# Order of the last value/gate evacuation and the first batch's second normalisation in the Scalar engine's program

A Trainium2 kernel in raw Bass, reviewed for correctness before it was run.

## The reference

~~~python
import numpy as np
import jax
import jax.numpy as jnp
def _softmax(x, axis=-1):
    return jax.nn.softmax(x, axis=axis)
def _gelu(x):
    return jax.nn.gelu(x, approximate=True)
def _silu(x):
    return jax.nn.silu(x)
def _sigmoid(x):
    return jax.nn.sigmoid(x)
def _layernorm(x, axis=-1, eps=1e-05):
    m = jnp.mean(x, axis=axis, keepdims=True)
    v = jnp.var(x, axis=axis, keepdims=True)
    return (x - m) / jnp.sqrt(v + eps)
def _scatter_add(tgt, idx, src, axis=0):
    return tgt.at[idx].add(src)
def _segment_sum(src, seg, n):
    return jax.ops.segment_sum(src, seg, n)
kernel_name = 'mk_decoder_postln_d1_seqx_r4_cb35d7'
def setup_inputs(seed: int=0):
    np.random.seed(seed)
    _w = jnp.asarray
    def _rec_inputs():
        import jax
        import jax.numpy as jnp
        _rk = jax.random.key(seed)
        x = -9.806e-05 + 1 * jax.random.normal(jax.random.fold_in(_rk, 1), (4, 1024, 256), jnp.float32)
        _lenS = 1024 - jax.random.randint(jax.random.fold_in(_rk, 7), (4,), 0, max(1, 1024 // 4) + 1, jnp.int32)
        _lenS2 = 64 - jax.random.randint(jax.random.fold_in(_rk, 8), (4,), 0, max(1, 64 // 4) + 1, jnp.int32)
        _ctx_1024P = jax.random.normal(jax.random.fold_in(_rk, 11), (4, 16, 256), jnp.float32)
        _ctx_1024c = jax.random.dirichlet(jax.random.fold_in(_rk, 511), 0.3 * jnp.ones((16,), jnp.float32), (4, 64))
        _ctx_1024t = jnp.einsum('bsk,bkd->bsd', _ctx_1024c, _ctx_1024P)
        _ctx_1024t = _ctx_1024t * jax.lax.rsqrt(jnp.mean(jnp.square(_ctx_1024t)) + 1e-12) * 0.953939
        ctx_1024 = -1.52775e-05 + 0.999936 * (_ctx_1024t + 0.3 * jax.random.normal(jax.random.fold_in(_rk, 611), (4, 64, 256), jnp.float32))
        return (x, ctx_1024)
    x, ctx_1024 = _rec_inputs()
    def _L0_attn_setup():
        import jax, jax.numpy as jnp
        import numpy as np
        LN_EPS = 1e-05
        def _forward(x, W_in, conv_w, conv_b, a_param, W_out, ln_w, ln_b):
            B, T, D = x.shape
            K = conv_w.shape[-1]
            proj = jnp.einsum('btd,ed->bte', x, W_in)
            gate, val = (proj[..., :D], proj[..., D:])
            g = jax.nn.sigmoid(gate)
            v = jax.lax.conv_general_dilated(val.transpose(0, 2, 1), conv_w, window_strides=(1,), padding=[(K // 2, K // 2)], feature_group_count=D, dimension_numbers=('NCH', 'OIH', 'NCH'))
            v = (v + conv_b[None, :, None]).transpose(0, 2, 1)
            a = jnp.tanh(a_param)
            gv = g * v
            def step(h, u):
                h = a * h + u
                return (h, h)
            h0 = jnp.zeros((B, D), dtype=x.dtype)
            _, y = jax.lax.scan(step, h0, gv.transpose(1, 0, 2))
            y = y.transpose(1, 0, 2)
            res = x + jnp.einsum('btd,ed->bte', y, W_out)
            mu = jnp.mean(res, axis=-1, keepdims=True)
            var = jnp.mean(jnp.square(res - mu), axis=-1, keepdims=True)
            return (res - mu) * jax.lax.rsqrt(var + LN_EPS) * ln_w + ln_b
        key = jax.random.key(seed)
        ks = jax.random.split(key, 6)
        B, T, D, K = (8, 512, 256, 5)
        x = jax.random.normal(ks[0], (B, T, D), dtype=jnp.float32)
        W_in = jax.random.normal(ks[1], (2 * D, D), dtype=jnp.float32) * (1.0 / np.sqrt(D))
        conv_w = jax.random.normal(ks[2], (D, 1, K), dtype=jnp.float32) * (1.0 / np.sqrt(K))
        conv_b = jax.random.normal(ks[3], (D,), dtype=jnp.float32) * 0.1
        a_param = jax.random.normal(ks[4], (D,), dtype=jnp.float32)
        W_out = jax.random.normal(ks[5], (D, D), dtype=jnp.float32) * (1.0 / np.sqrt(D))
        ln_w = jnp.ones((D,), dtype=jnp.float32)
        ln_b = jnp.zeros((D,), dtype=jnp.float32)
        return {'x': x, 'W_in': W_in, 'conv_w': conv_w, 'conv_b': conv_b, 'a_param': a_param, 'W_out': W_out, 'ln_w': ln_w, 'ln_b': ln_b}
    _L0_attn_all = _L0_attn_setup()
    _L0_attn_in = {k: v for k, v in _L0_attn_all.items() if k in ('W_in', 'conv_w', 'conv_b', 'a_param', 'W_out', 'ln_w', 'ln_b')}
    del _L0_attn_all
    def _L0_xattn_setup():
        import jax, jax.numpy as jnp
        import numpy as np
        D = 256
        NUM_ITERS = 3
        EPS = 1e-06
        SCALE = D ** (-0.5)
        def rmsnorm(x, w, eps=EPS):
            return x * jax.lax.rsqrt(jnp.mean(x * x, axis=-1, keepdims=True) + eps) * w
        def gru_cell(x, h, wih, whh, bih, bhh):
            gx = x @ wih.T + bih
            gh = h @ whh.T + bhh
            xr, xz, xn = jnp.split(gx, 3, axis=-1)
            hr, hz, hn = jnp.split(gh, 3, axis=-1)
            r = jax.nn.sigmoid(xr + hr)
            z = jax.nn.sigmoid(xz + hz)
            n = jnp.tanh(xn + r * hn)
            return (1.0 - z) * n + z * h
        key = jax.random.key(seed)
        ks = jax.random.split(key, 8)
        B, K, M, d = (8, 64, 1024, D)
        w_std = d ** (-0.5)
        return {'slots': jax.random.normal(ks[0], (B, K, d), jnp.float32), 'P': jax.random.normal(ks[1], (B, M, d), jnp.float32), 'Wq': jax.random.normal(ks[2], (d, d), jnp.float32) * w_std, 'Wk': jax.random.normal(ks[3], (d, d), jnp.float32) * w_std, 'Wv': jax.random.normal(ks[4], (d, d), jnp.float32) * w_std, 'gru_wih': jax.random.normal(ks[5], (3 * d, d), jnp.float32) * w_std, 'gru_whh': jax.random.normal(ks[6], (3 * d, d), jnp.float32) * w_std, 'gru_bih': jnp.zeros((3 * d,), jnp.float32), 'gru_bhh': jnp.zeros((3 * d,), jnp.float32), 'slot_norm_w': jnp.ones((d,), jnp.float32), 'input_norm_w': jnp.ones((d,), jnp.float32)}
    _L0_xattn_all = _L0_xattn_setup()
    _L0_xattn_in = {k: v for k, v in _L0_xattn_all.items() if k in ('Wq', 'Wk', 'Wv', 'gru_wih', 'gru_whh', 'gru_bih', 'gru_bhh', 'slot_norm_w', 'input_norm_w')}
    del _L0_xattn_all
    def _L0_ffn_setup():
        import jax, jax.numpy as jnp
        import numpy as np
        B, S, H, E = (2, 2048, 256, 8)
        SCALE = 0.5
        key = jax.random.key(seed)
        k1, k2 = jax.random.split(key)
        x = jax.random.normal(k1, (B, S, H), dtype=jnp.float32)
        gate_w = jax.random.normal(k2, (E, H), dtype=jnp.float32) * 0.02
        coeff = SCALE * (1.0 + 0.05 * jnp.arange(E, dtype=jnp.float32))
        expert_w = coeff[:, None, None] * jnp.eye(H, dtype=jnp.float32)
        return {'x': x, 'gate_w': gate_w, 'expert_w': expert_w}
    _L0_ffn_all = _L0_ffn_setup()
    _L0_ffn_in = {k: v for k, v in _L0_ffn_all.items() if k in ('gate_w', 'expert_w')}
    del _L0_ffn_all
    return {'x': x, 'ctx_1024': ctx_1024, 'L0_attn_W_in': _L0_attn_in['W_in'], 'L0_attn_conv_w': _L0_attn_in['conv_w'], 'L0_attn_conv_b': _L0_attn_in['conv_b'], 'L0_attn_a_param': _L0_attn_in['a_param'], 'L0_attn_W_out': _L0_attn_in['W_out'], 'L0_attn_ln_w': _L0_attn_in['ln_w'], 'L0_attn_ln_b': _L0_attn_in['ln_b'], 'L0_xattn_Wq': _L0_xattn_in['Wq'], 'L0_xattn_Wk': _L0_xattn_in['Wk'], 'L0_xattn_Wv': _L0_xattn_in['Wv'], 'L0_xattn_gru_wih': _L0_xattn_in['gru_wih'], 'L0_xattn_gru_whh': _L0_xattn_in['gru_whh'], 'L0_xattn_gru_bih': _L0_xattn_in['gru_bih'], 'L0_xattn_gru_bhh': _L0_xattn_in['gru_bhh'], 'L0_xattn_slot_norm_w': _L0_xattn_in['slot_norm_w'], 'L0_xattn_input_norm_w': _L0_xattn_in['input_norm_w'], 'L0_ffn_gate_w': _L0_ffn_in['gate_w'], 'L0_ffn_expert_w': _L0_ffn_in['expert_w']}
def reference(x, ctx_1024, L0_attn_W_in, L0_attn_conv_w, L0_attn_conv_b, L0_attn_a_param, L0_attn_W_out, L0_attn_ln_w, L0_attn_ln_b, L0_xattn_Wq, L0_xattn_Wk, L0_xattn_Wv, L0_xattn_gru_wih, L0_xattn_gru_whh, L0_xattn_gru_bih, L0_xattn_gru_bhh, L0_xattn_slot_norm_w, L0_xattn_input_norm_w, L0_ffn_gate_w, L0_ffn_expert_w):
    import jax
    import jax.numpy as jnp
    def _L0_attn_ref(x, W_in, conv_w, conv_b, a_param, W_out, ln_w, ln_b):
        import jax, jax.numpy as jnp
        import numpy as np
        LN_EPS = 1e-05
        def _forward(x, W_in, conv_w, conv_b, a_param, W_out, ln_w, ln_b):
            B, T, D = x.shape
            K = conv_w.shape[-1]
            proj = jnp.einsum('btd,ed->bte', x, W_in)
            gate, val = (proj[..., :D], proj[..., D:])
            g = jax.nn.sigmoid(gate)
            v = jax.lax.conv_general_dilated(val.transpose(0, 2, 1), conv_w, window_strides=(1,), padding=[(K // 2, K // 2)], feature_group_count=D, dimension_numbers=('NCH', 'OIH', 'NCH'))
            v = (v + conv_b[None, :, None]).transpose(0, 2, 1)
            a = jnp.tanh(a_param)
            gv = g * v
            def step(h, u):
                h = a * h + u
                return (h, h)
            h0 = jnp.zeros((B, D), dtype=x.dtype)
            _, y = jax.lax.scan(step, h0, gv.transpose(1, 0, 2))
            y = y.transpose(1, 0, 2)
            res = x + jnp.einsum('btd,ed->bte', y, W_out)
            mu = jnp.mean(res, axis=-1, keepdims=True)
            var = jnp.mean(jnp.square(res - mu), axis=-1, keepdims=True)
            return (res - mu) * jax.lax.rsqrt(var + LN_EPS) * ln_w + ln_b
        return _forward(x, W_in, conv_w, conv_b, a_param, W_out, ln_w, ln_b)
    def _L0_xattn_ref(slots, P, Wq, Wk, Wv, gru_wih, gru_whh, gru_bih, gru_bhh, slot_norm_w, input_norm_w):
        import jax, jax.numpy as jnp
        import numpy as np
        D = 256
        NUM_ITERS = 3
        EPS = 1e-06
        SCALE = D ** (-0.5)
        def rmsnorm(x, w, eps=EPS):
            return x * jax.lax.rsqrt(jnp.mean(x * x, axis=-1, keepdims=True) + eps) * w
        def gru_cell(x, h, wih, whh, bih, bhh):
            gx = x @ wih.T + bih
            gh = h @ whh.T + bhh
            xr, xz, xn = jnp.split(gx, 3, axis=-1)
            hr, hz, hn = jnp.split(gh, 3, axis=-1)
            r = jax.nn.sigmoid(xr + hr)
            z = jax.nn.sigmoid(xz + hz)
            n = jnp.tanh(xn + r * hn)
            return (1.0 - z) * n + z * h
        Pn = rmsnorm(P, input_norm_w)
        k_proj = Pn @ Wk.T
        v_proj = Pn @ Wv.T
        for _ in range(NUM_ITERS):
            sn = rmsnorm(slots, slot_norm_w)
            q_proj = sn @ Wq.T
            scores = jnp.einsum('bkd,bmd->bkm', q_proj, k_proj) * SCALE
            attn = jax.nn.softmax(scores, axis=-2)
            attn = attn / (jnp.sum(attn, axis=-1, keepdims=True) + EPS)
            updates = jnp.einsum('bkm,bmd->bkd', attn, v_proj)
            slots = gru_cell(updates, slots, gru_wih, gru_whh, gru_bih, gru_bhh)
        return slots
    def _L0_ffn_ref(x, gate_w, expert_w):
        import jax, jax.numpy as jnp
        import numpy as np
        B, S, H, E = (2, 2048, 256, 8)
        SCALE = 0.5
        scores = jnp.einsum('bsh,eh->bse', x, gate_w)
        chosen = jnp.argmax(scores, axis=-1)
        onehot = jax.nn.one_hot(chosen, gate_w.shape[0], dtype=x.dtype)
        expert_out = jnp.einsum('bsh,efh->bsef', x, expert_w)
        return x + jnp.einsum('bsef,bse->bsf', expert_out, onehot)
    x = _layernorm(x + _L0_attn_ref(x, L0_attn_W_in, L0_attn_conv_w, L0_attn_conv_b, L0_attn_a_param, L0_attn_W_out, L0_attn_ln_w, L0_attn_ln_b), axis=-1)
    x = _layernorm(x + _L0_xattn_ref(x, ctx_1024, L0_xattn_Wq, L0_xattn_Wk, L0_xattn_Wv, L0_xattn_gru_wih, L0_xattn_gru_whh, L0_xattn_gru_bih, L0_xattn_gru_bhh, L0_xattn_slot_norm_w, L0_xattn_input_norm_w), axis=-1)
    x = _layernorm(x + _L0_ffn_ref(x, L0_ffn_gate_w, L0_ffn_expert_w), axis=-1)
    return x
_drawn_inputs = setup_inputs
def setup_inputs(seed=0):
    import zlib
    import numpy as np
    out = dict(_drawn_inputs(seed))
    spreads = {'L0_attn_ln_w': (1.0, 0.2),
     'L0_attn_ln_b': (0.0, 0.1),
     'L0_xattn_gru_bih': (0.0, 0.1),
     'L0_xattn_gru_bhh': (0.0, 0.1),
     'L0_xattn_slot_norm_w': (1.0, 0.6),
     'L0_xattn_input_norm_w': (1.0, 0.2)}
    factors = {'L0_ffn_gate_w': 8.0}
    for name, (base, spread) in spreads.items():
        noise = np.random.default_rng([zlib.crc32(name.encode()), seed]).standard_normal(out[name].shape)
        drawn = base * np.exp(spread * noise) if base else spread * noise
        out[name] = jnp.asarray(drawn.astype(out[name].dtype))
    for name, factor in factors.items():
        out[name] = (out[name] * factor).astype(out[name].dtype)
    return out
~~~

## The kernel before

This version passed the check below.

Parts that the change does not touch are left out, as marked.

~~~python
from contextlib import ExitStack
import concourse.bass as bass
from concourse import mybir
ALU = mybir.AluOpType
ACT = mybir.ActivationFunctionType
F32 = mybir.dt.float32
F32R = mybir.dt.float32r
I32 = mybir.dt.int32
AX_X = mybir.AxisListType.X
P = 128
BANK = 512
EPS_LN = 1e-5
EPS_RMS = 1e-6
EPS_ATTN = 1e-6
B = 4
ITERS = 3
RSQRT_SEED = 0x5F3759DF
PASSES = ((0, 0), (1, 0), (0, 1))
def decoder_layer(nc, x, xT, ctxT, vecs, w_inT, w_outT, wq, wkT, wvT, wihT, whhT, gateT, expertT,
                  lnw, lnb, ident_in, order_in, out, x1_dram):
    TOK, D = x.shape
    M = ctxT.shape[1] // B
    T = TOK // B
    C = D // P
    J = T // BANK
    TJ = BANK // P
    NT = T // P
    G3 = wihT.shape[1]
    E = gateT.shape[1]
    K = 5
    HALO = K // 2
    V_CB, V_A, V_SN, V_IN, V_BIH, V_BHH = K, K + 1, K + 2, K + 3, K + 4, K + 7
    NV = K + 10
    STEPS = ITERS * B
    U = J * C
    SCALE = float(D) ** -0.5
    ROW = D + 2
    REGION = P + TOK
    NS = E + 1
    CW = P + NS
    NTL = TOK // P + E - 1
    TG = 3
    NG = NTL // TG
    SKIP = 65536
# ... lines 45 to 50 left out
    rows = nc.dram_tensor("sorted_rows", (E * REGION + P, ROW), F32, kind="Internal").ap()
    ew_dram = nc.dram_tensor("expert_plus", (D, E * D), F32, kind="Internal").ap()
# ... lines 53 to 58 left out
    with root:
        def space(stack, side=None):
            def sb(name, shape, dt=F32):
                return stack.enter_context(nc.sbuf_tensor(name, shape, dt, side=side))
            return sb
        def sem(name):
            return root.enter_context(nc.semaphore(name))
        sb = space(root)
        psum = root.enter_context(nc.psum_tensor("psum", [P, 8, BANK], F32))
# ... lines 68 to 96 left out
        RSQRT_OPS = 12
# ... lines 98 to 193 left out
        Z_B, XN_B, S_B = 2, 5, 6
        TURNS = (0, 4, 1)
        PAIRS = ITERS * 2
        QU = 2 * U
        NB = 2 * J
        LAST = PAIRS - 1
        UL = QU * LAST
        ew = full[:, :, 0:2, :].rearrange("p c b t -> p c (b t)")
        GROUPS = ((0, NT), (NT, NT), (2 * NT, NT), (3 * NT, TJ), (3 * NT + TJ, TJ))
        NGRP = len(GROUPS)
        BANK_OF = (6, 7, 6, 7, 6, 7, 6, 7, 6, 7, 6, 6, 7, 6, 7, 6, 7, 6, 7, 7, 6, 7, 6, 7, 7, 6, 7, 6, 7, 6, 4, 5)
        BEFORE = (None, None, 0, 1, 2, 3, 4, 5, 6, 7, 8, 10, None, 11, 12, 13, 14, 15, 16, 18, None, 19, 20, 21,
                  23, None, 24, 25, 26, 27, None, None)
        DEST_BEFORE = {12: 1, 20: 3, 25: 5}
        RANK_B = (7, 6, 6, 0, 0)
        RANK_AFTER = (9, 17, 22, None, 30)
        SOON = 3
        NSOON = 5 * TG
        NE = NSOON // TG
        NLAST = NTL - NSOON
# ... lines 214 to 307 left out
        HG = G3 // 2
        BM = B * M
        CT = C * T
        H_AT, L_AT = 2 * CT, 2 * CT
# ... lines 312 to 328 left out
        GB, VB, OB = 0, 2, 4
        TBS = (6, 7, 0, 1)
        TAPS = K - 1
        H2 = NT // 2
        WINDOWS = ((0, 1, 1, 0), (0, 2, 2, 1), (1, 2, 0, 2), (0, 1, 3, 0), (1, 2, 0, 3), (0, 1, 4, 0), (1, 2, 0, 4))
        FIRST = (0, 1, 3, 5)
        SECOND = (1, 2, 4, 6)
# ... lines 336 to 347 left out
        with nc.Block(no_gpsimd_drain=True) as block:
# ... lines 349 to 408 left out
                def load_x1(i):
                    b, cols = block_of(i)
                    if 2 <= i < 6:
                        sp.wait_ge(w_add, i - 1)
                    if i >= 6:
                        sp.wait_ge(w_mid, i - 5)
                    sp.dma_start(x1b[:, i % 2], x1_f[:, :, b, cols]).then_inc(x1_in3[i % 2], 16)
                sp.wait_ge(rc_set, 8)
                for c in range(C):
                    sp.dma_start(corner[:, c], corners(expertT, c), allow_slow_non_contiguous=True).then_inc(gw_in, 16)
                sp.dma_start(eyeg[:, :, P:P + E], chunks(gateT)).then_inc(gw_in, 16)
                sp.dma_start(ew_dram, expertT).then_inc(plus_out, 16)
                sp.wait_ge(plus_out, 16)
                sp.wait_ge(corner_set, 1)
                for c in range(C):
                    sp.dma_start(corners(ew_dram, c), corner[:, c], allow_slow_non_contiguous=True).then_inc(plus_out, 16)
                sp.wait_ge(ss_mm, NB * (PAIRS - 2))
                sp.wait_ge(ssum_done, NB * (PAIRS - 2))
                for i in range(2):
                    sp.wait_ge(x1_saved[i], 16 * NB)
                for i in range(NB + 2):
                    load_x1(i)
                sp.wait_ge(tile_mm, 2 * NT)
                sp.wait_ge(plus_out, 16 * (C + 1))
                sp.dma_start(ew, chunks(ew_dram)).then_inc(ew_in, 16)
                for i in range(NB + 2, 2 * NB):
                    load_x1(i)
                def row_of(i):
                    at = a_base[0:1, i:i + 1] if i < NSOON else t_base[0:1, i - NSOON:i - NSOON + 1]
                    return sp.value_load(at)
                def gather(i, at_row, signal):
                    sp.dma_start(gat[:, i % (4 * TG), :], rows[bass.ds(at_row, P), :]).then_inc(signal, 16)
                sp.wait_ge(base_set, 1)
                places = [row_of(i) for i in range(TG)]
                for g in range(SOON):
                    sp.wait_ge(row_out[g], 16 * GROUPS[g][1])
                for i in range(NSOON):
                    if i >= 4 * TG and i % TG == 0:
                        sp.wait_ge(turn_mm, i - 3 * TG)
                        sp.wait_ge(idx_done, i // TG - 3)
                    gather(i, places[i] if i < TG else row_of(i), gat_in[i // TG % 4])
                sp.wait_ge(base_set, 2)
                places = [row_of(NSOON + i) for i in range(TG)]
                for g in range(SOON, NGRP):
                    sp.wait_ge(row_out[g], 16 * GROUPS[g][1])
                for g in range(NE, NG):
                    sp.wait_ge(turn_mm, TG * (g - 3))
                    sp.wait_ge(idx_done, g - 3)
                    for t in range(TG):
                        i = TG * g + t
                        gather(i, places[t] if g == NE else row_of(i), gat_first[t] if g == NE else gat_in[g % 4])
                for r in range(4):
                    sp.wait_ge(out_saved[r], 16 * TG * len(range(r, NG, 4)))
            @block.scalar
            def _(act):
                def values(b, c):
                    n = C * b + c
                    if b > 0:
                        act.wait_ge(conv, TAPS * (n - C + 1))
                    for j in range(J):
                        act.wait_ge(val_mm, J * n + j + 1)
                        act.activation(val[:, c, HALO + j * BANK:HALO + (j + 1) * BANK],
                                       psum[:, VB + j, :], ACT.Copy).then_inc(val_ev, 1)
                    act.wait_ge(val_ev, J * n + J)
                    if b > 1:
                        act.wait_ge(scanned, n - 2 * C + 1)
                    act.activation(cvs[b % 2][:, c, :], val[:, c, 0:T], ACT.Identity, bias=col(c, V_CB),
                                   scale=col(c, 0)).then_inc(tap_act, 1)
                    if b > 1:
                        act.wait_ge(out_mm, NT * (b - 1))
                    for j in range(J):
                        act.wait_ge(gate_mm, J * n + j + 1)
                        act.activation(gates[:, b % 2, c, cols_of(j)], psum[:, GB + j, :],
                                       ACT.Sigmoid).then_inc(gate_ev, 1)
                def window(w):
                    lo, hi, n1, n2 = WINDOWS[w]
                    if w in (1, 2, 6):
                        act.preload_act_table_set("natural_log_exp_and_others")
                    if n1 > 0:
                        act.wait_ge(agg1, NT * n1)
                    if n2 > 0:
                        act.wait_ge(agg2, NT * n2)
                    act.activation(rss[:, lo:hi], mvs[:, lo:hi, :, 1], ACT.Ln, bias=epsc[:, 2:3]).then_inc(ln_act, 1)
                    act.wait_ge(ln_act, 2 * w + 1)
                    act.activation(rss[:, lo:hi], rss[:, lo:hi], ACT.Exp, scale=-0.5).then_inc(ln_act, 1)
                def first_rows(b, lo=0, hi=NT):
                    act.wait_ge(off1, b + 1)
                    for t in range(lo, hi):
                        act.activation(res[:, b % 2, t, :], res[:, b % 2, t, :], ACT.Identity,
                                       bias=nms[:, 0, t:t + 1], scale=rss[:, 0, t:t + 1]).then_inc(n1_done, 1)
                def second_rows(b, lo=0, hi=NT):
                    act.wait_ge(off2, b + 1)
                    for t in range(lo, hi):
                        act.activation(res[:, b % 2, t, :], res[:, b % 2, t, :], ACT.Identity,
                                       bias=nms[:, 1, t:t + 1], scale=rss[:, 1, t:t + 1]).then_inc(n2_done, 1)
                def row_roots(b):
                    act.wait_ge(ms_step, 2 * b + 2)
                    act.activation(rrs[:, b], rrs[:, b], ACT.Ln, bias=epsc[:, 0:1]).then_inc(rr_act, 1)
                    act.wait_ge(rr_act, 2 * b + 1)
                    act.activation(rrs[:, b], rrs[:, b], ACT.Exp, scale=-0.5).then_inc(rr_act, 1)
                def context_squares():
                    act.wait_ge(cx_in, 16)
                    act.activation(kT, cx, ACT.Square).then_inc(ctx_sq, 1)
                    act.wait_ge(consts_in, 80)
                    act.activation(neg[:], ident[:], ACT.Copy, scale=-1.0).then_inc(neg_set, 1)
                def context_scale():
                    act.wait_ge(kv_in, 32)
                    for w in (wk_r, wv_r):
                        for c in range(C):
                            act.activation(w[:, c, :], w[:, c, :], ACT.Copy, scale=col(c, V_IN)).then_inc(kv_scaled, 1)
                    act.wait_ge(ctx_ms, 1)
                    act.preload_act_table_set("natural_log_exp_and_others")
                    act.activation(crs, psum[:, TBS[1], 0:BM], ACT.Ln, bias=epsc[:, 0:1]).then_inc(ctx_act, 1)
                    act.wait_ge(ctx_act, 1)
                    act.activation(crs, crs, ACT.Exp, scale=-0.5).then_inc(ctx_act, 1)
                def keys_values():
                    for c in range(C):
                        act.wait_ge(k_mm, c + 1)
                        act.activation(kT[:, c, :], psum[:, TBS[c], 0:BM], ACT.Copy, scale=SCALE).then_inc(k_ev, 1)
                    for c in range(C):
                        act.wait_ge(v_mm, c + 1)
                        act.activation(v_sb[:, c].rearrange("p b m -> p (b m)"), psum[:, OB + c, 0:BM],
                                       ACT.Copy).then_inc(v_ev, 1)
                def folded():
                    for c in range(C):
                        act.wait_ge(fold_mm, c + 1)
                        act.activation(fold[:, c].rearrange("p b m -> p (b m)"), psum[:, TBS[c], 0:BM], ACT.Copy,
                                       scale=col(c, V_SN)).then_inc(fold_ev, 1)
                def free_part(n):
                    if n > 2:
                        act.wait_ge(vp_out[n % 3], 64 * (n // 3))
                def value_high(i):
                    act.wait_ge(vp_mm, i + 1)
                    free_part(high_part(i))
                    act.activation(value_parts[high_part(i) % 3][:], psum[:, value_bank(i), 0:HG],
                                   ACT.Copy).then_inc(vp_hi, 1)
                def value_low(i):
                    act.wait_ge(vp_sub, i + 1)
                    free_part(high_part(i) + 2)
                    act.activation(value_parts[(high_part(i) + 2) % 3][:], psum[:, value_bank(i), 0:HG],
                                   ACT.Copy).then_inc(vp_lo, 1)
                def new_slots(b, lo=0, hi=H2):
                    if b == B - 1:
                        act.wait_ge(add_done, NT * B)
                    for q in range(lo, hi):
                        i = H2 * b + q
                        tok_cols = slice(2 * q * P, 2 * (q + 1) * P)
                        turned = psum[:, turn_bank(i), :].rearrange("p (c n) -> p c n", c=C)
                        act.wait_ge(x1_T, 2 * i + 2)
                        act.activation(full[:, :, b, tok_cols], turned, ACT.Copy).then_inc(x1_ev, 1)
                        act.activation(slots[0][:, :, b, tok_cols], turned, ACT.Copy).then_inc(x1_hi, 1)
                def low_slots(b):
                    for q in range(H2):
                        i = H2 * b + q
                        tok_cols = slice(2 * q * P, 2 * (q + 1) * P)
                        act.wait_ge(x1_rest, i + 1)
                        act.activation(slots[1][:, :, b, tok_cols],
                                       psum[:, turn_bank(i), :].rearrange("p (c n) -> p c n", c=C),
                                       ACT.Copy).then_inc(x1_low, 1)
                def spread_roots(f, bank):
                    act.wait_ge(rr_mm, f + 1)
                    if f > 0:
                        act.wait_ge(attn_done, f)
                    act.activation(pair_banks(inv), psum[:, bank:bank + J, :], ACT.Copy).then_inc(rstd_done, 1)
                def first_exponentials():
                    act.wait_ge(topped, 2)
                    act.activation(sc[:], sc[:], ACT.Exp, bias=small[:, 1:2],
                                   accum_out=small[:, 2:3]).then_inc(exped, 1)
                def first_normaliser():
                    act.wait_ge(d_mm, 1)
                    act.activation(pair_banks(inv), psum[:, S_B:S_B + J, :], ACT.Ln, bias=epsc[:, 1:2]).then_inc(d_ln, 1)
                    act.wait_ge(d_ln, 1)
                    act.activation(inv[:], inv[:], ACT.Exp, scale=-1.0).then_inc(d_rd, 1)
                act.wait_ge(vec_in, 16)
                act.activation(acol[:], vec[:, :, V_A], ACT.Tanh).then_inc(consts_set, 1)
                act.wait_ge(consts_set, 10)
                values(0, 0)
                values(0, 1)
                context_squares()
                values(1, 0)
                values(1, 1)
                context_scale()
                window(0)
                keys_values()
                first_rows(0)
                folded()
                values(2, 0)
                values(2, 1)
                value_high(0)
                value_high(1)
                value_low(0)
                value_low(1)
                window(1)
                first_rows(1)
                row_roots(0)
                value_high(2)
                value_high(3)
                values(3, 0)
                value_low(2)
                value_low(3)
                second_rows(0)
                values(3, 1)
                window(2)
                new_slots(0)
                row_roots(1)
                low_slots(0)
                second_rows(1)
                window(3)
                first_rows(2)
                new_slots(1)
                spread_roots(0, OB)
                low_slots(1)
                window(4)
                first_exponentials()
                second_rows(2)
                row_roots(2)
                first_normaliser()
                window(5)
                act.preload_act_table_set("sigmoid_and_others")
                first_rows(B - 1, 0, TJ)
                def rms(f):
                    act.wait_ge(ss_mm, NB * (f - 1))
                    act.wait_ge(attn_done, f)
                    act.preload_act_table_set("natural_log_exp_and_others")
                    act.activation(pair_banks(inv), psum[:, S_B:S_B + J, :], ACT.Ln,
                                   bias=epsc[:, 0:1]).then_inc(ss_ln, 1)
                    act.wait_ge(ss_ln, f - 1)
                    act.activation(inv[:], inv[:], ACT.Exp, scale=-0.5).then_inc(rstd_done, 1)
                    act.preload_act_table_set("sigmoid_and_others")
                def exponentials(f):
                    act.wait_ge(topped, 2 * f + 2)
                    act.activation(sc[:], sc[:], ACT.Exp, bias=small[:, 1:2],
                                   accum_out=small[:, 2:3]).then_inc(exped, 1)
                def normaliser(f):
                    act.wait_ge(d_mm, f + 1)
                    act.preload_act_table_set("natural_log_exp_and_others")
                    act.activation(pair_banks(inv), psum[:, S_B:S_B + J, :], ACT.Ln,
                                   bias=epsc[:, 1:2]).then_inc(d_ln, 1)
                    act.wait_ge(d_ln, f + 1)
                    act.activation(inv[:], inv[:], ACT.Exp, scale=-1.0).then_inc(d_rd, 1)
                    act.preload_act_table_set("sigmoid_and_others")
                def r_gate(k, q):
                    c, u = q % C, QU * k + q
                    act.wait_ge(r_mm, u + 1)
                    if u > 2:
                        act.wait_ge(s_dve, u - 2)
                    act.activation(X(u), psum[:, r_bank(u), :], ACT.Sigmoid,
                                   bias=brz[:, c, 0:1]).then_inc(r_act, 1)
                def n_gate(k, q):
                    c, u = q % C, QU * k + q
                    act.wait_ge(t2_dve, u + 1)
                    act.activation(X(u), X(u), ACT.Tanh, bias=col(c, V_BIH + 2)).then_inc(n_act, 1)
                def z_gate(k, q):
                    c, u = q % C, QU * k + q
                    act.wait_ge(z_mm, u + 1)
                    if u > 2:
                        act.wait_ge(s_dve, u - 2)
                    act.activation(Z(u), psum[:, Z_B + u % 2, :], ACT.Sigmoid,
                                   bias=brz[:, c, 1:2]).then_inc(z_act, 1)
                def squares(k, m):
                    h, j = m // J, m % J
                    act.wait_ge(s_dve, QU * k + C * (m + 1))
                    act.wait_ge(ssum_done, NB * k + m)
                    act.activation(sqb[:], full[:, :, seq(k, h), blk(j)], ACT.Square).then_inc(sq_done, 1)
                def row(n):
                    act.wait_ge(score_ev, n + 1)
                    if n >= 3 * NT:
                        act.wait_ge(row_out[0], 16 * NT)
                    wide = psum[:, BANK_OF[n], 0:C * CW].rearrange("p (c w) -> p c w", c=C)[:, :, 0:P]
                    act.activation(rowb[:, row_slot(n), 0:D].rearrange("p (c w) -> p c w", c=C), wide, ACT.Identity,
                                   bias=scs[:, n, E:E + 1]).then_inc(row_ev, 1)
                def row_square(n):
                    act.wait_ge(row_ev, n + 1)
                    if n > 0:
                        act.wait_ge(sq_ev, n)
                    act.activation(junk[:], rowb[:, row_slot(n), 0:D], ACT.Square,
                                   accum_out=ssq[:, n:n + 1]).then_inc(sq_ev, 1)
                def copy_turned(i):
                    act.wait_ge(turn_mm, i + 1)
                    if i >= TG:
                        act.wait_ge(y_mm, i - TG + 1)
                    act.activation(wT[:, i % TG].rearrange("p c n -> p (c n)"), turned(i),
                                   ACT.Copy).then_inc(turn_ev, 1)
                def inverse(p):
                    r, t = part(p)
                    act.wait_ge(var_done, p + 1)
                    act.activation(rs3[:, r, t], mv3[:, r, t, 1], ACT.Ln).then_inc(ln_done, 1)
                    act.wait_ge(ln_done, p + 1)
                    act.activation(rs3[:, r, t], rs3[:, r, t], ACT.Exp, scale=-0.5).then_inc(rs_done, 1)
                def normalise(p):
                    r, tiles_of = part(p)
                    g = min(p, NG - 1)
                    act.wait_ge(nm_done, p + 1)
                    if 4 <= p < NG:
                        act.wait_ge(out_saved[g % 4], 16 * TG * (g // 4))
                    for t in range(tiles_of.start, tiles_of.stop):
                        i = TG * g + t
                        act.activation(og[:, i % (4 * TG), :], expert_out(i), ACT.Identity,
                                       bias=nm3[:, r, t:t + 1], scale=rs3[:, r, t:t + 1]).then_inc(out_ready, 1)
                        if g < NE and t < TG - 1 and TG * g + 6 + t < NSOON:
                            copy_turned(TG * g + 6 + t)
                act.wait_ge(bias_set, C)
                r_gate(0, 0)
                first_rows(B - 1, TJ, NT)
                new_slots(2, 0, H2 // 2)
                n_gate(0, 0)
                z_gate(0, 0)
                r_gate(0, 1)
                new_slots(2, H2 // 2, H2)
                window(6)
                row_roots(B - 1)
                act.preload_act_table_set("sigmoid_and_others")
                n_gate(0, 1)
                z_gate(0, 1)
                second_rows(B - 1, 0, TJ)
                r_gate(0, 2)
                second_rows(B - 1, TJ, NT)
                n_gate(0, 2)
                z_gate(0, 2)
                r_gate(0, 3)
                new_slots(B - 1, 0, H2 // 2)
                n_gate(0, 3)
                new_slots(B - 1, H2 // 2, H2)
                z_gate(0, 3)
                r_gate(0, 4)
                spread_roots(1, S_B)
                n_gate(0, 4)
                z_gate(0, 4)
                squares(0, 0)
                r_gate(0, 5)
                exponentials(1)
                n_gate(0, 5)
                z_gate(0, 5)
                squares(0, 1)
                r_gate(0, 6)
                n_gate(0, 6)
                normaliser(1)
                z_gate(0, 6)
                r_gate(0, 7)
                n_gate(0, 7)
                z_gate(0, 7)
                squares(0, 2)
                for k in range(1, LAST):
                    later = k + 2 < PAIRS
                    r_gate(k, 0)
                    n_gate(k, 0)
                    z_gate(k, 0)
                    squares(k - 1, 3)
                    r_gate(k, 1)
                    n_gate(k, 1)
                    z_gate(k, 1)
                    r_gate(k, 2)
                    rms(k + 1)
                    n_gate(k, 2)
                    z_gate(k, 2)
                    if later:
                        squares(k, 0)
                    r_gate(k, 3)
                    n_gate(k, 3)
                    z_gate(k, 3)
                    r_gate(k, 4)
                    exponentials(k + 1)
                    n_gate(k, 4)
                    z_gate(k, 4)
                    if later:
                        squares(k, 1)
                    r_gate(k, 5)
                    n_gate(k, 5)
                    z_gate(k, 5)
                    r_gate(k, 6)
                    normaliser(k + 1)
                    n_gate(k, 6)
                    z_gate(k, 6)
                    if later:
                        squares(k, 2)
                    r_gate(k, 7)
                    n_gate(k, 7)
                    if not later:
                        act.wait_ge(d_mm, PAIRS)
                        act.wait_ge(at_lo, 2 * PAIRS)
                        row(0)
                        row(1)
                    z_gate(k, 7)
                row_square(0)
                row_square(1)
                row(2)
                row_square(2)
                for q, (first, second, third, fourth) in enumerate((
                        (3, 4, 5, 6), (7, 8, 9, 10), (11, 12, 13, 14), (15, 16, 17, 18), (19, None, 20, 21),
                        (23, None, None, None), (None, None, 24, 25), (26, 27, None, None))):
                    r_gate(LAST, q)
                    if q == 5:
                        row(22)
                    if first is not None:
                        row(first)
                    if second is not None:
                        row(second)
                    if q == 5:
                        row_square(22)
                    if first is not None:
                        row_square(first)
                    n_gate(LAST, q)
# ... lines 811 to 2056 left out
_NAMES = ['x', 'xT', 'ctxT', 'vecs', 'w_inT', 'w_outT', 'wq', 'wkT', 'wvT', 'wihT', 'whhT', 'gateT', 'expertT',
          'lnw', 'lnb', 'ident', 'order']
def kernel(x, ctx_1024, L0_attn_W_in, L0_attn_conv_w, L0_attn_conv_b, L0_attn_a_param, L0_attn_W_out, L0_attn_ln_w,
# ... lines 2060 to 2076 left out
    arrays = {
# ... lines 2078 to 2085 left out
        'order': np.tile(np.arange(n_exp, 0, -1, dtype=np.float32), (128, 1)),
# ... lines 2087 to 2089 left out
    for name in _NAMES:
        a = np.ascontiguousarray(arrays[name])
        maps[f"in_{name}"] = a
        args.append(nc.dram_tensor(f"in_{name}", a.shape, mybir.dt.from_np(a.dtype), kind="ExternalInput").ap())
    out = nc.dram_tensor("out_0", rows.shape, mybir.dt.float32, kind="ExternalOutput").ap()
    x1 = nc.dram_tensor("x1_scratch", rows.shape, mybir.dt.float32, kind="Internal").ap()
# ... lines 2096 to 2099 left out
~~~

## The change

The Scalar engine's program for the projection and LayerNorm phase is reordered so that the value and gate evacuation of batch 3, chunk 1 directly follows the value-part copies. The row normalisation of batch 0 (`second_rows(0)`) moves behind it, just before `window(2)`. The last convolution tap and gates then become available earlier, the projection PSUM banks are released sooner, and the two sigmoid users sit closer together. No instruction or semaphore count changes.

~~~diff
--- before.py
+++ after.py
@@ -605,10 +605,10 @@
                 value_high(3)
                 values(3, 0)
                 value_low(2)
                 value_low(3)
+                values(3, 1)
                 second_rows(0)
-                values(3, 1)
                 window(2)
                 new_slots(0)
                 row_roots(1)
                 low_slots(0)
~~~

## The check

The check is the build for the chip, then a run in the instruction-level simulator with its race detector on. The run must end, and the outputs must be finite and agree with the reference within bounds. The ways it can end:

A. it passes
B. a data race: two accesses to the same memory (SBUF, PSUM or DRAM) that nothing orders, a PSUM bank conflict among them
C. a semaphore race: a wait that different increments can meet, or an increment or clear that is not ordered with a wait and can change what the wait sees
D. deadlock or hang: instructions wait on each other for ever, whether the build finds the cycle, the simulator stops, or the run times out
E. NaN or inf turns up in an output or on the way
F. wrong values: finite, but they differ from the reference by more than the check allows
G. a read of memory that was never written or still holds another tile's data, or an access out of bounds
H. the build refuses the kernel: no space, an operand or instruction that the hardware rules do not allow, or a check of the builder such as low-precision accumulation
I. the chip stops the program with an error

## The review, before the run

The sizes are C=2, J=2, NT=8, TAPS=4 and B=4. Only the Scalar program changes: `values(3, 1)` now precedes `second_rows(0)`. Every semaphore has the same number of increments. What can break is a wait cycle, or an ordering that the old sequence gave for free.

**Wait cycle.** `values(3, 1)` has n=7. It needs `conv` >= 24, `val_mm` >= 15 and 16, `scanned` >= 4, `out_mm` >= 16, and `gate_mm` >= 15 and 16. `values(3, 0)`, which already ran before `second_rows(0)`, needs `conv` >= 20, `scanned` >= 3 and the same `out_mm` >= 16. Batch 1's output projection needs both of its scans, so `scanned` >= 4 adds nothing. The new demands are the convolution of (2,1) and the projection of (3,1). The question is whether either needs `n2_done` from batch 0.

- Convolution (2,1) takes its first tap from `values(2, 1)`, which runs much earlier.
- Rewriting `nms[:, 1]` for batch 1 follows `window(2)`, which followed `values(3, 1)` in the passing version too. That rewrite therefore cannot stand ahead of convolution (2,1).
- The residual add of batch 2 reuses `res[:, 0]`, but it needs scan (2,1) and so comes after that convolution.
- Projection (3,1) uses the same batch input as (3,0). Its PSUM banks are released by `values(3, 0)`.
- The remaining doubt is the unseen TensorE order: are the batch 0 transposes, which wait for `n2_done`, queued ahead of projection (3,1)? `new_slots(0)` copies all four turned banks before `low_slots(0)` releases any, so four banks are held at once. `TBS = (6, 7, 0, 1)` includes gate banks 0 and 1, which are free only after the gates of (3,1) are evacuated. This points to projection first. An interleaving after the first two transposes cannot be excluded from the shown lines.

**Same-engine reuse of `rss[:, 1]`.** `second_rows(0)` reads `rss[:, 1, t:t + 1]` as its scale. `window(2)` is `(1, 2, 0, 2)`, so its `Ln` overwrites `rss[:, 1]`. Before, `values(3, 1)` stood between them, and its `act.wait_ge(val_ev, J * n + J)` waited on a later Scalar instruction. Now only the table preload and `agg2` >= 16 stand between, and `agg2` need not imply `n2_done`.

This is a write after a read on one strict FIFO engine. The earlier instruction takes its per-partition scale before the later one can write. The Trainium skill page on ScalarE also describes a table load as followed by a drain, if the preload issues one here. The code does guard a same-engine write after write (`sq_ev` around `junk`), so a strict detector is conceivable. This is the place of least trust.

**Checked and found safe**
- `rss[:, 1]` for batch 0 is written by `window(1)` and stays intact until `window(2)`. `off2` >= 1 still guards `second_rows(0)`.
- `nms[:, 1]`: `window(2)` still follows all eight reads in program order, so an `ln_act`-gated rewrite still comes after them.
- `val[:, 1]` is guarded by `conv` >= 24, which covers convolution (2,1).
- `cvs[1][:, 1]` was last used by n=3 and is guarded by `scanned` >= 4.
- `gates[:, 1, 1]` is guarded by `out_mm` >= 16.
- Consumers of `n2_done` see it later but with the same counts. Consumers of `val_ev`, `tap_act` and `gate_ev` see them earlier, after the same buffer guards.
- Activation tables: `Identity` has no table set of its own to demand. `window(2)` still preloads the log/exp set after the last `Sigmoid`.
- Numerics, shapes and dtypes are unchanged, and no value is computed from different inputs.

The visible dependencies close the cycle question except for the TensorE queue order. The `rss` overlap is ordered by an in-order engine.

A 0.67, B 0.16, C 0.01, D 0.13, E 0.005, F 0.01, G 0.005, H 0.005, I 0.005

Forecast: A.

## The result

The version failed with a data race.

~~~text
RaceCondition: Single-core race (core 0)
WRITE(rss) without proper synchronization with prior op READ(rss) which is Activation instruction #86, but this WRITE is only synchronized with Activation instructions through #82.
Prior Instruction I-656 : ACT Activation wait:S[off2]>=1 out=[dt.float32@res_set:[[4096, 128], [1, 256]]] in=[dt.float32@res_set:[[4096, 128], [1, 256]], dt.float32@nms_set+8:[[16, 128], [1, 1]], dt.float32@rss_set+8:[[16, 128], [1, 1]], 0] func=ActivationFunctionType.Identity  update:S[n2_done]++1
Current Instruction I-666 : ACT Activation wait:S[agg2]>=16 out=[dt.float32@rss_set+8:[[16, 128], [1, 8]]] in=[dt.float32@mvs_set+17:[[32, 128], [2, 8]], dt.float32@epsc_set+2:[[3, 128], [1, 1]], 1, 0] func=ActivationFunctionType.Ln  update:S[ln_act]++1
~~~

## The repair

A later version passed the same check. Against the failing version:

~~~diff
--- before.py
+++ after.py
@@ -602,18 +602,19 @@
                 first_rows(1)
                 row_roots(0)
                 value_high(2)
                 value_high(3)
                 values(3, 0)
                 value_low(2)
                 value_low(3)
                 values(3, 1)
                 second_rows(0)
+                act.wait_ge(n2_done, NT)
                 window(2)
                 new_slots(0)
                 row_roots(1)
                 low_slots(0)
                 second_rows(1)
                 window(3)
                 first_rows(2)
                 new_slots(1)
                 spread_roots(0, OB)
~~~

## Why

The fault is the adjacency that the change creates: `second_rows(0)` now stands directly before `window(2)`. Each of the eight activations in `second_rows(0)` reads `scale=rss[:, 1, t:t + 1]`. `WINDOWS[2]` is `(1, 2, 0, 2)`, so `window(2)` writes `rss[:, 1:2]`, which is the same eight columns, with its `Ln`. The only semaphore wait between the last of those reads and that `Ln` is `act.wait_ge(agg2, NT * n2)`, that is `agg2 >= 16`.

The tool message names exactly this pair. The read is at `rss_set+8`, one element, with wait `off2>=1`: row t = 0 of `second_rows(0)`. The write is at `rss_set+8`, eight elements, with `agg2>=16`.

The numbers in the message can be counted out. Count only activations, from 1, in the failing order:

- The opening `Tanh` is #1.
- Through `row_roots(0)` there are 71.
- `value_high(2)` and `value_high(3)` make 73, `values(3, 0)` makes 78, and `value_low(2)` and `value_low(3)` make 80.
- `values(3, 1)` is #81 to #85: two value copies, the first tap, two sigmoids.
- `second_rows(0)` is #86 to #93.

So #86 is its first row, as the tool says. #82 is the second value copy of `values(3, 1)`. It carries the sixteenth increment of `val_ev`, and `act.wait_ge(val_ev, J * n + J)` with n = 7 waits for 16. This is the last wait by which the engine learned of its own completions before `window(2)`. Neither `off2` nor `agg2` carried anything later. The other seven rows, #87 to #93, are equally uncovered; the message names only the first.

In the passing order `second_rows(0)` was #81 to #88 and the value copies of `values(3, 1)` were #89 and #90. The same `val_ev >= 16` wait then proved completion through #90, which covers all eight reads. That wait was written to order the value copies before the first tap. It also ordered the reads of `rss[:, 1]` before their overwrite, and the move took that away.

The repair adds one line, `act.wait_ge(n2_done, NT)`, between the two calls. In the printed code only `second_rows` increments `n2_done`, once per row, and `second_rows(1)` comes later. The value 8 is therefore reached only when #93 has completed. The `Ln` is then ordered after every read, and the `Exp` follows through `ln_act`. The wait is on earlier instructions of the same engine, so it adds no cycle of its own.

This cures the missing order and does not merely silence the check. The repair keeps `values(3, 1)` in its new place, and the repaired version passed, so that earlier position causes neither a deadlock nor wrong values.

The evidence does not settle whether the overlap would ever change a number; the failing run shows no output values.

## On a chip

Nothing shown settles harm on a chip. The skill's ScalarE page says back-to-back ACTIVATEs overlap by about 93 ns, but no page measures a later ACTIVATE overwriting an earlier one's scale operand. The same page attaches a drain of about 1.4 µs to a table-set switch, so if the preload in `window(2)` emits a load there, the last reads are probably finished before the `Ln` writes.

## The review in hindsight

The review found the exact pair, saw that the `val_ev` self-wait no longer stood between, and called it the place of least trust. It still forecast A, with B at 0.16.

The step that went wrong is the conclusion "The `rss` overlap is ordered by an in-order engine." Issue order was taken for completion order, and no line of code closed the suspicion.

The printed program argues against that assumption. It waits on its own engine between dependent activations nearly everywhere: `act.wait_ge(ln_act, 2 * w + 1)`, `act.wait_ge(rr_act, 2 * b + 1)`, and `act.wait_ge(sq_ev, n)` for reuse of `junk`. The other overwrites of `rss` also have such a wait after the last read: `val_ev` before `window(1)` and `window(3)`, `ln_act` before `window(4)` and `window(5)`, `rr_act` before `window(6)`. Only `window(2)` had lost its own, so the "strict detector" was the likelier case.

The 0.13 kept for a deadlock over the TensorE order was not borne out: the repaired version has the same order and passed.

## What to carry to other kernels

When calls on one engine are reordered, list for each reused buffer the last read and the next write, and find the wait between them that proves the read complete. Program order on the same engine did not count for the race detector here, even for a write after a read. A wait placed for another purpose may be the only thing that gives this order, so moving the call that contains it can remove it. The remedy that passed here was a wait on the semaphore that the readers themselves increment, at the count of the last reader, which no other increment could have reached.
